# A change to a kernel

A Trainium2 kernel in raw Bass. Each change is traced through the code before it is run; then its result is given, and at the end why.

## The inputs

From the reference program:

~~~python
kernel_name = 'mk_adj_preln_d1_adj_r2_95023a'
_drawn_inputs = setup_inputs
def setup_inputs(seed: int=0):
    np.random.seed(seed)
    _w = jnp.asarray
    def _rec_inputs():
        import jax
        import jax.numpy as jnp
        _gk = jax.random.key(seed)
        x = -1.394e-06 + 0.9999 * jax.random.normal(jax.random.fold_in(_gk, 1), (4096, 256), jnp.float32)
        _a = jax.random.bernoulli(jax.random.fold_in(_gk, 2), 0.000976562, (4096, 4096))
        _a = jnp.logical_or(_a, jnp.swapaxes(_a, -1, -2))
        _a = jnp.logical_or(_a, jnp.eye(4096, dtype=bool))
        adj = _a
        return (x, adj)
    x, adj = _rec_inputs()
    def _L0_gnn_setup():
        import jax, jax.numpy as jnp
        import numpy as np
        import math
        N = 4096
        D_IN = 256
        LOCAL_D = 256
        GLOBAL_D = 256
        key = jax.random.key(seed)
        ks = jax.random.split(key, 16)
        s = 1.0 / math.sqrt(D_IN)
        adj = jax.random.bernoulli(ks[0], 0.01, (N, N))
        adj = adj | jnp.eye(N, dtype=bool)
        return {'adj_matrix': adj, 'x': jax.random.normal(ks[1], (N, D_IN), jnp.float32), 'masked_x': jax.random.normal(ks[2], (N, D_IN), jnp.float32), 'Wlq': jax.random.normal(ks[3], (D_IN, LOCAL_D), jnp.float32) * s, 'Wlk': jax.random.normal(ks[4], (D_IN, LOCAL_D), jnp.float32) * s, 'Wlv': jax.random.normal(ks[5], (D_IN, D_IN), jnp.float32) * s, 'blv': jax.random.normal(ks[6], (D_IN,), jnp.float32) * 0.01, 'Wgq': jax.random.normal(ks[7], (D_IN, GLOBAL_D), jnp.float32) * s, 'Wgk': jax.random.normal(ks[8], (D_IN, GLOBAL_D), jnp.float32) * s, 'Wgv': jax.random.normal(ks[9], (D_IN, D_IN), jnp.float32) * s, 'bgv': jax.random.normal(ks[10], (D_IN,), jnp.float32) * 0.01, 'Wes': jax.random.normal(ks[11], (D_IN, 1), jnp.float32) * s, 'Wev': jax.random.normal(ks[12], (D_IN, D_IN), jnp.float32) * s, 'bev': jax.random.normal(ks[13], (D_IN,), jnp.float32) * 0.01}
    _L0_gnn_all = _L0_gnn_setup()
    _L0_gnn_in = {k: v for k, v in _L0_gnn_all.items() if k in ('masked_x', 'Wlq', 'Wlk', 'Wlv', 'blv', 'Wgq', 'Wgk', 'Wgv', 'bgv', 'Wes', 'Wev', 'bev')}
    del _L0_gnn_all
    return {'x': x, 'adj': adj, 'L0_gnn_masked_x': _L0_gnn_in['masked_x'], 'L0_gnn_Wlq': _L0_gnn_in['Wlq'], 'L0_gnn_Wlk': _L0_gnn_in['Wlk'], 'L0_gnn_Wlv': _L0_gnn_in['Wlv'], 'L0_gnn_blv': _L0_gnn_in['blv'], 'L0_gnn_Wgq': _L0_gnn_in['Wgq'], 'L0_gnn_Wgk': _L0_gnn_in['Wgk'], 'L0_gnn_Wgv': _L0_gnn_in['Wgv'], 'L0_gnn_bgv': _L0_gnn_in['bgv'], 'L0_gnn_Wes': _L0_gnn_in['Wes'], 'L0_gnn_Wev': _L0_gnn_in['Wev'], 'L0_gnn_bev': _L0_gnn_in['bev']}
def setup_inputs(seed=0):
    import zlib
    import numpy as np
    out = dict(_drawn_inputs(seed))
    spreads = {}
    factors = {'L0_gnn_blv': 8.0,
     'L0_gnn_Wgq': 4.893,
     'L0_gnn_Wgk': 5.133,
     'L0_gnn_Wgv': 2.667,
     'L0_gnn_bgv': 8.0,
     'L0_gnn_bev': 64.0}
    for name, (base, spread) in spreads.items():
        noise = np.random.default_rng([zlib.crc32(name.encode()), seed]).standard_normal(out[name].shape)
        drawn = base * np.exp(spread * noise) if base else spread * noise
        out[name] = jnp.asarray(drawn.astype(out[name].dtype))
    for name, factor in factors.items():
        out[name] = (out[name] * factor).astype(out[name].dtype)
    return out
~~~

## The kernel

This version passes the check below. Parts that the changes do not touch are left out, as marked.

~~~python
from contextlib import ExitStack
import concourse.bass as bass
from concourse import mybir
P = 128
F32, F16, U8, I32 = mybir.dt.float32, mybir.dt.float16, mybir.dt.uint8, mybir.dt.int32
ALU, ACT = mybir.AluOpType, mybir.ActivationFunctionType
AX_X = mybir.AxisListType.X
BLOCK = 512
CPB = BLOCK // P
GROUP = 2 * BLOCK
CPG = GROUP // P
H_SCALE = 2.0 ** 10
Q_TOP = 2.0 ** 12
W_SCALE = 2.0 ** 14
V_SCALE = 2.0 ** 10
LN_P_SCALE = 10.397207708399179
EPS = 1e-5
MASKED = 1e9
TINY = 1e-18
def build(nc, x, adj, mxT, mx, WlqT, WlkT, Wlv, blv, WgqT, WgkT, Wgv, bgv, Wes, Wev, bev, out):
    N, D = x.shape
    T = N // P
    NB = N // BLOCK
    NG = N // GROUP
    DC = D // P
    NP = T // 2
    NPER = NP * NG
    PC = 12
    QH = 3
    LAG_E = 5
    LAG_V = 6
    NS = 5
    NPT = 3
    NBI = 3
    XG = 4
    LAST = 2 * NG * (NP - 1)
    END = LAST - 4
    SCALE = float(D) ** -0.5
# ... lines 39 to 44 left out
    with ExitStack() as ctx:
        def sb(name, shape, dt=F32):
            return ctx.enter_context(nc.sbuf_tensor(name, shape, dt))
        def psum(name, shape, dt=F32):
            return ctx.enter_context(nc.psum_tensor(name, shape, dt))
        def sem(name):
            return ctx.enter_context(nc.semaphore(name))
        ps_x = psum("ps_x", [P, 2, BLOCK])
        ps_v = psum("ps_v", [P, BLOCK])
        ps_w = psum("ps_w", [P, BLOCK])
        ps_u = psum("ps_u", [P, 2, 2 * D])
        ps_q = psum("ps_q", [P, 2, 2 * D])
# ... lines 57 to 62 left out
        hT = sb("hT", [P, T, 2 * DC, P], F16)
        hW = sb("hW", [P, NG, 3, 2, BLOCK], F16)
        v_rows = sb("v_rows", [P, T, 2 * D], F16)
        h_rows = v_rows
# ... lines 67 to 70 left out
        h32 = p_base[:, :].rearrange("p (g j d) -> p g j d", g=2, j=CPB)
# ... lines 72 to 75 left out
        bias = sb("bias", [P, NBI, 2, BLOCK])
# ... lines 77 to 95 left out
        q_hl = sb("q_hl", [P, 2, 7, P], F16)
        qT = sb("qT", [P, 2, 2 * 7, P], F16)
        xm = sb("xm", [P, 2, 2, D])
        wgv_sb = xm[:, 0]
        g_sb = xm[:, 1]
        t_sb = sb("t_sb", [P, 2, D])
        wlv_sb = t_sb[:, :]
        r_base = sb("r_base", [P, 2 * D])
        r12 = r_base[:, :].rearrange("p (t d) -> p t d", t=2)
# ... lines 105 to 118 left out
        ones32 = sb("ones32", [P, P])
        eps_sb = sb("eps_sb", [P, 1])
        xbarT = sb("xbarT", [P, DC])
        st6 = sb("st6", [P, XG, CPB, 6])
        mv = sb("mv", [P, XG, CPB, 2])
        sd = sb("sd", [P, XG, CPB])
        rs_h = sb("rs_h", [P, XG, CPB])
        nb_h = sb("nb_h", [P, XG, CPB])
# ... lines 127 to 131 left out
        rmax = sb("rmax", [P, 2])
        rclamp = sb("rclamp", [P, 2])
        rpow = sb("rpow", [P, 2])
        cq = sb("cq", [P, 2, 2])
# ... lines 136 to 163 left out
        s_x = [sem(f"s_x{i}") for i in range(XG)]
        s_hT = [sem(f"s_hT{i}") for i in range(NB)]
        s_qT = [sem(f"s_qT{i}") for i in range(2)]
# ... lines 167 to 175 left out
        s_const = sem("s_const")
        s_bn, s_mv, s_sd, s_rs, s_nb = (sem(n) for n in ("s_bn", "s_mv", "s_sd", "s_rs", "s_nb"))
        s_h, s_hhi, s_hlo = sem("s_h"), sem("s_hhi"), sem("s_hlo")
        s_x0_half, s_q0 = sem("s_x0_half"), sem("s_q0")
        s_mps, s_m = sem("s_mps"), sem("s_m")
        s_wtop, s_wsum, s_wcl, s_wscale, s_vunit, s_whi, s_wlo = (
            sem(n) for n in ("s_wtop", "s_wsum", "s_wcl", "s_wscale", "s_vunit", "s_whi", "s_wlo"))
# ... lines 183 to 185 left out
        s_q, s_rowscale, s_cq, s_invc, s_big, s_gsc = (
            sem(n) for n in ("s_q", "s_rowscale", "s_cq", "s_invc", "s_big", "s_gsc"))
        s_qf, s_qs, s_qhi, s_qlo = (sem(n) for n in ("s_qf", "s_qs", "s_qhi", "s_qlo"))
# ... lines 189 to 204 left out
        def plain(g, c, b, hl):
            return hT[:, (2 * g + b) * CPB:(2 * g + b + 1) * CPB, hl * DC + c, :]
        def mixed(g, f, hl):
            return hW[:, g, f, hl]
        A21, A22, A11, A12, S1, S2, S3, S4 = range(8)
        def ring(count, size):
            return 16 * (count // size + 1)
# ... lines 212 to 215 left out
        V_AT = {2: (0,), 3: (1, 2), 4: (3,), 5: (4, 5), 6: (6,), 7: (7, 8), 8: (9,), 9: tuple(range(10, 16))}
        BIAS_AT = {2: (0, 1), 3: (2,), 4: (3,), 5: (4,), 6: (5,), 7: (6,)}
        OUT_AT = {2: (0,), 3: (1,), 4: (2,), 5: (3,), 6: (4,)}
        X_AT = {1: (4, 5), 2: (6,), 3: (7,)}
        Q1_AT = 7
        HALVES = 3
        WARM = 9
        WARM_2 = 6
        VLAG = 1
        G_AT = 5
        G_COPY = 7
        V_G = max(n for n in range(sum(len(V_AT.get(b, ())) for b in range(G_AT + 1))) if n % 3 == 0)
        def rows_done(g):
            return g + 1 + min(g + 1, HALVES)
        def hT_full(k):
            return 32 if k < HALVES else 16
        def v_bank(n):
            return (ps_u[:, 1], ps_q[:, 1], ps_q[:, 0])[n % 3]
        def p_rows(u):
            if u < END:
                return p_hl[:, u % 2]
            k = (u - END) % 5
            return p_hl[:, k] if k < 2 else p_more[:, (2 * NPER - 3 + k - 2) % NBI]
# ... lines 239 to 242 left out
        def mx_home(n):
            return mx_homes[(n - QH) % 4]
        def scale_steps(n):
            return 3 * min(n, QH) + 5 * max(n - QH, 0)
        def t_rows(n):
            return end_rows[:, 0] if n == NP - 2 else t_sb[:, :, :]
        def turned(u):
            return (s_pT[u % NPT], ring(u, NPT)) if u < LAST else (s_pT_end[u - LAST], 16)
        @block.sync
        def _(sp):
            def load_x(g):
                if g >= XG:
                    sp.wait_ge(s_h, CPB * (g - XG + 1))
                    sp.wait_ge(s_bn, CPB * (g - XG + 1))
                if g == 0:
                    sp.dma_start(xg[:, 0, 0:2], x_groups[0][:, 0:2]).then_inc(s_x0_half, 16)
                    return
                sp.dma_start(xg[:, g % XG], x_groups[g]).then_inc(s_x[g % XG], 16)
            def transpose_h(g):
                if g < HALVES:
                    for i in range(2):
                        sp.wait_ge(s_hlo, 2 * g + i + 1)
                        k = g * CPB + 2 * i
                        sp.dma_start_transpose(hT[:, k:k + 2].rearrange("p k c q -> p (k c) q"),
                                               h_rows[:, k:k + 2].rearrange("p k d -> p (k d)")).then_inc(s_hT[g], 16)
                    return
                sp.wait_ge(s_hhi, rows_done(g))
                sp.wait_ge(s_hlo, rows_done(g))
                sp.dma_start_transpose(
                    hT[:, g * CPB:(g + 1) * CPB].rearrange("p k c q -> p (k c) q"),
                    h_rows[:, g * CPB:(g + 1) * CPB].rearrange("p k d -> p (k d)")).then_inc(s_hT[g], 16)
            def transpose_q(n):
                if n == 0:
                    sp.wait_ge(s_q0, 2)
                else:
                    sp.wait_ge(s_qlo, n)
                if n >= 2:
                    sp.wait_ge(s_p4, NG * (n - 1))
                    sp.wait_ge(s_p7, NG * (n - 1))
                if NG * n >= PC:
                    sp.dma_start_transpose(qT[:, n % 2], q_hl[:, :, :, :].rearrange("p a f d -> p (a f d)")
                                           ).then_inc(s_qT[n % 2], 16)
                else:
                    sp.dma_start_transpose(qT[:, n % 2, 0:8],
                                           q_hl[:, :, :, :].rearrange("p a f d -> p (a f d)")[:, 0:8 * P]
                                           ).then_inc(s_qT[n % 2], 16)
# ... lines 289 to 298 left out
            def load_adj(p):
                if p >= 2:
                    sp.wait_ge(s_bias, 2 * (p - 1))
                n, g = p // NG, p % NG
                sp.dma_start(adj8[:, p % 2], adj_pairs[n][:, :, g * GROUP:(g + 1) * GROUP]).then_inc(s_adj[p % 2], 16)
            def load_mxT_q(n):
                if n == 1:
                    sp.dma_start(mxT_f[:, :, :, :], mxT_pairs[n]).then_inc(s_mxq1, 16)
                    return
                if n >= 2:
                    sp.wait_ge(s_q, n)
                    sp.wait_ge(s_side, 1)
                sp.dma_start(mxT_q[:, :, :, :], mxT_pairs[n]).then_inc(s_mxq, 16)
# ... lines 312 to 333 left out
            def load_rows(n):
# ... lines 335 to 342 left out
                sp.dma_start(xm[:, 0], x_pairs[n]).then_inc(s_xm, 16)
                sp.dma_start(xm[:, 1], mx_pairs[n]).then_inc(s_xm, 16)
            def store(n):
                sp.wait_ge(s_fin, n + 1)
                sp.dma_start(out_pairs[n], t_rows(n)).then_inc(s_out, 16)
            def cols(w):
                return w.rearrange("(c p) d -> p c d", p=P)
            load_x(0)
            sp.dma_start(wq_t, cols(WlqT)).then_inc(s_wqk, 16)
            sp.dma_start(wk_t, cols(WlkT)).then_inc(s_wqk, 16)
            sp.dma_start(xg[:, 0, 2:4], x_groups[0][:, 2:4]).then_inc(s_x[0], 16)
            load_mxT_q(0)
            load_x(1)
            load_mxT_q(1)
            sp.dma_start(wlv_sb, cols(Wlv)).then_inc(s_wlv, 16)
            load_x(2)
            for g in range(NB):
                transpose_h(g)
                if g == 0:
                    transpose_q(0)
                    load_adj(0)
                    load_x(3)
                if g == 1:
                    load_adj(1)
                for k in X_AT.get(g, ()):
# ... lines 368 to 419 left out
        def _(pool):
            nc.gpsimd.memset(ones16[:, :], 1.0).then_inc(s_const, 1)
            nc.gpsimd.memset(ones32[:, :], 1.0).then_inc(s_const, 1)
            nc.gpsimd.memset(eps_sb[:, :], EPS / H_SCALE ** 2).then_inc(s_const, 1)
            def h_low(g):
                if g < HALVES:
                    for i in range(2):
                        pool.wait_ge(s_hhi, 2 * g + i + 1)
                        k = g * CPB + 2 * i
                        nc.gpsimd.tensor_tensor(h_rows[:, k:k + 2, D:2 * D], h32[:, g % 2, 2 * i:2 * i + 2],
                                                h_rows[:, k:k + 2, 0:D], ALU.subtract).then_inc(s_hlo, 1)
                    return
                pool.wait_ge(s_h, CPB * (g + 1))
                nc.gpsimd.tensor_copy(h_rows[:, g * CPB:(g + 1) * CPB, 0:D], h32[:, g % 2]).then_inc(s_hhi, 1)
                pool.wait_ge(s_hhi, rows_done(g))
                nc.gpsimd.tensor_tensor(h_rows[:, g * CPB:(g + 1) * CPB, D:2 * D], h32[:, g % 2],
                                        h_rows[:, g * CPB:(g + 1) * CPB, 0:D], ALU.subtract).then_inc(s_hlo, 1)
# ... lines 437 to 443 left out
            def split(src, hi, lo, done):
                pool.wait_ge(s_tw, step[0])
                nc.gpsimd.tensor_copy(hi, src).then_inc(s_tw, 1)
                step[0] += 1
                pool.wait_ge(s_tw, step[0])
                nc.gpsimd.tensor_tensor(lo, src, hi, ALU.subtract).then_inc(done, 1)
            def keys_t1(g):
                for b in (2 * g, 2 * g + 1):
                    pool.wait_ge(s_hT[b], hT_full(b))
                if g:
                    pool.wait_ge(s_t4, g)
                forms(twv[:, 0], plain(g, 0, 1, 0), plain(g, 0, 1, 1), ALU.add)
                forms(twv[:, 0], twv[:, 0], plain(g, 0, 0, 0), ALU.subtract)
# ... lines 457 to 545 left out
            pool.wait_ge(s_xm_end, 32)
            nc.gpsimd.tensor_tensor(edge_rows[:, 1], edge_rows[:, 1], edge_rows[:, 0], ALU.add).then_inc(s_rest_end, 1)
            pool.wait_ge(s_e_end, 2)
            nc.gpsimd.tensor_tensor(edge_rows[:, 0], end_rows[:, 3], edge_rows[:, 0], ALU.add).then_inc(s_rest_end, 1)
        @block.scalar
        def _(act):
            def h_deviation(g):
                b = g % XG
                act.wait_ge(s_mv, CPB * (g + 1))
                if g == 0:
                    act.wait_ge(s_const, 3)
                if g >= XG:
                    act.wait_ge(s_rs, g - XG + 1)
                nc.scalar.activation(sd[:, b], mv[:, b, :, 1], ACT.Sqrt, bias=eps_sb[:, 0:1],
                                     scale=1.0 / H_SCALE ** 2).then_inc(s_sd, 1)
            def h_apply(g):
                b = g % XG
                act.wait_ge(s_nb, g + 1)
                if g >= 2:
                    act.wait_ge(s_hlo, rows_done(g - 2))
                for j in range(CPB):
                    nc.scalar.activation(h32[:, g % 2, j], xg[:, b, j], ACT.Relu, bias=nb_h[:, b, j:j + 1],
                                         scale=rs_h[:, b, j:j + 1]).then_inc(s_h, 1)
                    if g < HALVES and j % 2:
                        h_high_half(g, j // 2)
            def h_high_half(g, i):
                act.wait_ge(s_h, CPB * g + 2 * i + 2)
                k = g * CPB + 2 * i
                nc.scalar.activation(h_rows[:, k:k + 2, 0:D], h32[:, g % 2, 2 * i:2 * i + 2], ACT.Copy
                                     ).then_inc(s_hhi, 1)
            def q_high_first():
                act.wait_ge(s_cq, 1)
                for t, at in ((0, A11), (1, A21)):
                    nc.scalar.activation(q4[:, 0, at:at + 2], ps_q[:, t, 0:D].rearrange("p (c d) -> p c d", c=DC),
                                         ACT.Copy, scale=cq[:, 0, t:t + 1]).then_inc(s_qf, 1)
            def q_keep():
                act.wait_ge(s_q, 2)
                nc.scalar.activation(f32q[:, 0:4].rearrange("p (t c) d -> p t c d", t=2)[:, ::-1],
                                     ps_u[:, 0].rearrange("p (t c d) -> p t c d", t=2, c=DC), ACT.Copy
                                     ).then_inc(s_qf, 1)
            def v_high(n):
                act.wait_ge(s_vp, n + 1)
# ... lines 588 to 590 left out
            def q_scale(n):
                act.wait_ge(s_cq, n + 1)
                act.wait_ge(s_gsc, n + 1)
                if n >= 2:
                    act.wait_ge(s_qlo, n - 1)
                for t, at in ((1, A21), (0, A11)):
                    rows = f32q[:, at:at + 2] if n == 1 else ps_q[:, t, 0:D].rearrange("p (c d) -> p c d", c=DC)
                    scale = cqs[:, t:t + 1] if n >= QH else cq[:, n % 2, t:t + 1]
                    nc.scalar.activation(f32q[:, at:at + 2], rows, ACT.Copy, scale=scale).then_inc(s_qf, 1)
            def weights_high():
                act.wait_ge(s_nscale, 1)
                act.wait_ge(s_gev, 5)
                nc.scalar.activation(m_hl[:, 0], mge[:, :, :], ACT.Copy, scale=nscale[:, 0:1]).then_inc(s_mwhi, 1)
            def wev_high():
                act.wait_ge(s_mwlo, 1)
                act.wait_ge(s_q, QH)
                nc.scalar.activation(wev_hl[:, 0], wev_sb[:, :, :], ACT.Copy, scale=nscale[:, 1:2]).then_inc(s_wvhi, 1)
            def mx_high(n):
                act.wait_ge(s_mscale, n - QH + 1)
                act.wait_ge(s_qT[(n - 1) % 2], ring(n - 1, 2))
                for t in range(2):
                    nc.scalar.activation(mx_rows[:, t], mx_rows[:, t], ACT.Copy, scale=mscale[:, t:t + 1]).then_inc(s_ms, 1)
                act.wait_ge(s_ms, 2 * (n - QH + 1))
                nc.scalar.activation(mx_hl[:, :, 0], mx_rows, ACT.Copy).then_inc(s_mhi, 1)
            def q_high(n):
                if n >= 1:
                    act.wait_ge(s_qT[(n - 1) % 2], ring(n - 1, 2))
                if NG * n >= PC:
                    act.wait_ge(s_qs, 4 * (n - PC // NG + 1))
                    nc.scalar.activation(q_hl[:, 0], f32q[:, 1:8], ACT.Copy).then_inc(s_qhi, 1)
                else:
                    act.wait_ge(s_qf, 2 * n + 3)
                    nc.scalar.activation(q4[:, 0], f32q[:, 0:4], ACT.Copy).then_inc(s_qhi, 1)
            q4 = q_hl[:, :, :, :].rearrange("p a f d -> p (a f d)")[:, 0:8 * P].rearrange("p (a f d) -> p a f d", a=2, d=P)
# ... lines 625 to 657 left out
            def p_high(u):
# ... lines 659 to 668 left out
                elif u >= 2:
                    act.wait_ge(*turned(u - 2))
                nc.scalar.activation(p_rows(u)[:, 0], s32[:, p % NS, t], ACT.Copy).then_inc(s_phi, 1)
            h_deviation(0)
            act.wait_ge(s_mps, 1)
            nc.scalar.activation(m_sb, ps_pro.rearrange("p (c d) -> p c d", c=DC), ACT.Copy,
                                 scale=SCALE).then_inc(s_m, 1)
            for g in range(NB):
                h_apply(g)
                if g + 1 < NB:
                    h_deviation(g + 1)
                if g == 0:
                    q_high_first()
                    q_keep()
                if g == 1:
                    act.wait_ge(s_wscale, 1)
                    nc.scalar.activation(w_hl[:, 0], wlv_sb, ACT.Copy, scale=w_scale[:, 0:1]).then_inc(s_whi, 1)
                if g == G_COPY:
                    act.wait_ge(s_mps, 2)
# ... lines 688 to 740 left out
        def _(pe):
# ... lines 742 to 750 left out
            def project(n, width):
                if n == 0:
                    pe.wait_ge(s_mxq, 16)
                elif n == 1:
                    pe.wait_ge(s_mxq1, 16)
                elif n == 2:
                    pe.wait_ge(s_mxq, 32)
                else:
                    pe.wait_ge(s_mT, 16 * (n - QH + 1))
                    if n == QH:
                        pe.wait_ge(s_mwlo, 1)
                if n >= 2:
                    pe.wait_ge(s_qf, 2 * n + 1)
                if n == 2:
                    pe.wait_ge(s_vlo, T // 2)
                    pe.wait_ge(s_gev, 4)
                if n >= 4:
                    pe.wait_ge(s_c2, 2 * (n - 3))
                if n >= QH:
                    split_product(n, m_hl, width).then_inc(s_q, 1)
                    return
                src = mxT_f if n == 1 else mxT_q
                for t in range(2):
                    for c in range(DC):
                        bank = ps_u[:, 0, t * D:(t + 1) * D] if n == 1 else ps_q[:, t, 0:width]
                        last = nc.tensor.matmul(bank, src[:, t, c], mge[:, c, 0:width], start=c == 0,
                                                stop=c == DC - 1)
                last.then_inc(s_q, 1)
            def side_scores():
                pe.wait_ge(s_gev, 4)
                pe.wait_ge(s_wgv, 32)
                for n, src in ((0, mxT_q), (1, mxT_f)):
# ... lines 783 to 787 left out
            def q_form(n, f, hl):
                if NG * n >= PC:
                    return qT[:, n % 2, hl * 7 + f - 1]
                return qT[:, n % 2, hl * 4 + f]
# ... lines 792 to 794 left out
                return nc.tensor.matmul(bank, q_form(n, f, 0), keys(0), start=False, stop=stop, skip_group_check=True)
            def classic(p, t, b):
                n, g = p // NG, p % NG
                if g == 0 and t == 0 and b == 0:
                    pe.wait_ge(s_qT[n % 2], ring(n, 2))
                if n == 0:
                    k = 2 * g + b
                    pe.wait_ge(s_hT[k], hT_full(k))
                bank, free, full = {(0, 0): (ps_w[:, :], s_o11, s_p2), (0, 1): (ps_v[:, :], s_o12, s_p3),
                                    (1, 0): (ps_x[:, 1], s_o21, s_p4), (1, 1): (ps_x[:, 0], s_o22, s_p7)}[t, b]
                if p >= 1:
                    pe.wait_ge(free, p)
                if p == 0 and t == 1 and b == 1:
                    pe.wait_ge(s_wcl, 1)
                half = (A21, A22) if t else (A11, A12)
                product(bank, n, g, half[0], lambda hl: plain(g, 0, b, hl), True, False)
                product(bank, n, g, half[1], lambda hl: plain(g, 1, b, hl), False, True).then_inc(full, 1)
            def p1(p):
                n, g = p // NG, p % NG
                if g == 0:
                    pe.wait_ge(s_qT[n % 2], ring(n, 2))
                if p == PC:
                    pe.wait_ge(s_o22, PC)
                elif p == PC + 1:
# ... lines 819 to 918 left out
            def v_product(n):
                if n == 0:
                    pe.wait_ge(s_wlo, 1)
                if n == V_G + 3:
                    pe.wait_ge(s_m, 2)
                if n >= 3:
                    pe.wait_ge(s_vlo, n - 2)
                k = n // 2
                pe.wait_ge(s_hT[k], hT_full(k))
                bank = v_bank(n)
                for j in range(2):
                    first = True
# ... lines 931 to 937 left out
            def mean_columns(g):
                pe.wait_ge(s_hhi, rows_done(g))
                pe.wait_ge(s_hlo, rows_done(g))
                if g == 0:
                    pe.wait_ge(s_qf, 3)
                for kc in range(g * CPB, (g + 1) * CPB):
                    for c in range(DC):
                        for hl in range(2):
                            at = hl * D + c * P
                            last = nc.tensor.matmul(ps_mean[:, c:c + 1], h_rows[:, kc, at:at + P], ones16[:, 0:1],
                                                    start=kc + c + hl == 0, stop=kc == T - 1 and hl == 1,
                                                    skip_group_check=True)
                if g == NB - 1:
                    last.then_inc(s_xbar, 1)
# ... lines 952 to 957 left out
            def keep_busy(count):
                for _ in range(count):
                    nc.tensor.matmul(ps_w[:, 0:P], ones32[:, :], ones32[:, :], start=True, stop=True)
            pe.wait_ge(s_const, 2)
            keep_busy(WARM)
            pe.wait_ge(s_wqk, 32)
            weight_product(wq_t, wk_t)
            for b in range(NB):
                if b == 0:
                    pe.wait_ge(s_m, 1)
                    project(0, D)
                    project(1, D)
                    pe.wait_ge(s_wtop, 1)
                    nc.tensor.matmul(ps_norm, ones32[:, :], w_top[:, :], start=True, stop=True).then_inc(s_wsum, 1)
                    mean_columns(0)
                    keep_busy(WARM_2)
                if b >= 1:
                    for t in range(2):
                        classic((b - 1) // 2, t, (b - 1) % 2)
                if b >= 2:
                    mean_columns(b - 1)
                for n in V_AT.get(b, ()):
# ... lines 980 to 1049 left out
                    project(n, D + 2)
        @block.vector
        def _(dve):
            def h_stats(g):
                b = g % XG
                if g:
                    dve.wait_ge(s_x[b], 16 * (g // XG + 1))
                for j in range(CPB):
                    if g == 0 and j == 0:
                        dve.wait_ge(s_x0_half, 16)
                    if g == 0 and j == 2:
                        dve.wait_ge(s_x[0], 16)
                    nc.vector.bn_stats(st6[:, b, j], xg[:, b, j]).then_inc(s_bn, 1)
                for j in range(CPB):
                    dve.wait_ge(s_bn, CPB * g + j + 1)
                    nc.vector.bn_aggr(mv[:, b, j], st6[:, b, j]).then_inc(s_mv, 1)
            def h_scales(g):
                b = g % XG
                dve.wait_ge(s_sd, g + 1)
                if g >= XG:
                    dve.wait_ge(s_h, CPB * (g - XG + 1))
                nc.vector.reciprocal(rs_h[:, b], sd[:, b]).then_inc(s_rs, 1)
                dve.wait_ge(s_rs, g + 1)
                dve.wait_ge(s_mv, CPB * (g + 1))
                nc.vector.scalar_tensor_tensor(nb_h[:, b], mv[:, b, :, 0], -1.0, rs_h[:, b], ALU.mult, ALU.mult
                                               ).then_inc(s_nb, 1)
            def q_rows(n):
                k = scale_steps(n)
                dve.wait_ge(s_q, n + 1)
                rows = ps_q[:, :, 0:D]
                if n == 1:
                    dve.wait_ge(s_qf, 3)
                    rows = f32q[:, 0:4].rearrange("p (t c) d -> p t (c d)", t=2)
                nc.vector.tensor_reduce(rmax[:, ::-1] if n == 1 else rmax[:, :], rows, AX_X, ALU.max,
                                        apply_absolute_value=True).then_inc(s_rowscale, 1)
                if n >= QH:
                    dve.wait_ge(s_mu, n - QH + 1)
# ... lines 1087 to 1292 left out
                    v_rows[:, 2 * n:2 * n + 2, D:2 * D], v_bank(n).rearrange("p (k d) -> p k d", k=2),
                    V_SCALE / (H_SCALE * W_SCALE), v_rows[:, 2 * n:2 * n + 2, 0:D], ALU.mult, ALU.subtract
                    ).then_inc(s_vlo, 1)
            def q_low_first(t):
                dve.wait_ge(s_qf, t + 1)
                at = (A11, A21)[t]
                nc.vector.scalar_tensor_tensor(
                    q4[:, 1, at:at + 2], ps_q[:, t, 0:D].rearrange("p (c d) -> p c d", c=DC), cq[:, 0, t:t + 1],
                    q4[:, 0, at:at + 2], ALU.mult, ALU.subtract).then_inc(s_q0, 1)
            q4 = q_hl[:, :, :, :].rearrange("p a f d -> p (a f d)")[:, 0:8 * P].rearrange("p (a f d) -> p a f d", a=2, d=P)
            def w_tops():
                dve.wait_ge(s_wlv, 16)
                nc.vector.tensor_reduce(w_top[:, :], wlv_sb.rearrange("p c d -> p (c d)"), AX_X, ALU.max,
                                        apply_absolute_value=True).then_inc(s_wtop, 1)
            def w_scales():
                dve.wait_ge(s_wsum, 1)
# ... lines 1309 to 1325 left out
                else:
                    out12(k // 2)
                    out22(k // 2)
            h_stats(0)
            h_scales(0)
            h_stats(1)
            q_rows(0)
            h_scales(1)
            q_low_first(0)
            q_low_first(1)
            w_tops()
            q_row_scales(0)
            h_stats(2)
            h_scales(2)
            w_scales()
            h_stats(3)
            h_scales(3)
            w_low()
# ... lines 1344 to 1500 left out
def kernel(x, adj, L0_gnn_masked_x, L0_gnn_Wlq, L0_gnn_Wlk, L0_gnn_Wlv, L0_gnn_blv, L0_gnn_Wgq, L0_gnn_Wgk,
# ... lines 1502 to 1506 left out
    N, D = mx.shape
# ... lines 1508 to 1526 left out
    args = [nc.dram_tensor(name, a.shape, mybir.dt.from_np(a.dtype), kind="ExternalInput").ap()
            for name, a in arrays.items()]
    args.append(nc.dram_tensor("out", (N, D), F32, kind="ExternalOutput").ap())
# ... lines 1530 to 1532 left out
~~~

## The check

Each version is built for the chip and then run in the instruction-level simulator with its race detector on. The run must end, and the outputs must be finite and agree with the reference within bounds. A version can fail by a data race, a semaphore race, a deadlock, NaN or inf, wrong values, a read of memory that it has not written, or a refusal by the build. The simulator fills memory that was never written with NaN and refuses most reads of bytes that still belong to an earlier tile.

## Change 1, to the kernel above

~~~diff
--- before.py
+++ after.py
@@ -98,6 +98,7 @@
         xm = sb("xm", [P, 2, 2, D])
         wgv_sb = xm[:, 0]
         g_sb = xm[:, 1]
+        ident = xm[:, 1, 0, 0:P]
         t_sb = sb("t_sb", [P, 2, D])
         wlv_sb = t_sb[:, :]
         r_base = sb("r_base", [P, 2 * D])
@@ -176,7 +177,8 @@
         s_const = sem("s_const")
         s_bn, s_mv, s_sd, s_rs, s_nb = (sem(n) for n in ("s_bn", "s_mv", "s_sd", "s_rs", "s_nb"))
         s_h, s_hhi, s_hlo = sem("s_h"), sem("s_hhi"), sem("s_hlo")
-        s_x0_half, s_q0 = sem("s_x0_half"), sem("s_q0")
+        s_x0_half, s_tr, s_thi, s_tlo = (sem(n) for n in ("s_x0_half", "s_tr", "s_thi", "s_tlo"))
+        s_qfirst, s_cq0, s_qtr, s_qthi, s_qtlo = (sem(n) for n in ("s_qfirst", "s_cq0", "s_qtr", "s_qthi", "s_qtlo"))
         s_mps, s_m = sem("s_mps"), sem("s_m")
         s_wtop, s_wsum, s_wcl, s_wscale, s_vunit, s_whi, s_wlo = (
             sem(n) for n in ("s_wtop", "s_wsum", "s_wcl", "s_wscale", "s_vunit", "s_whi", "s_wlo"))
@@ -219,6 +221,7 @@
         X_AT = {1: (4, 5), 2: (6,), 3: (7,)}
         Q1_AT = 7
         HALVES = 3
+        TP = 2
         WARM = 9
         WARM_2 = 6
         VLAG = 1
@@ -227,8 +230,19 @@
         V_G = max(n for n in range(sum(len(V_AT.get(b, ())) for b in range(G_AT + 1))) if n % 3 == 0)
         def rows_done(g):
             return g + 1 + min(g + 1, HALVES)
-        def hT_full(k):
-            return 32 if k < HALVES else 16
+        def keys_ready(k):
+            if k < TP:
+                return s_tlo, 2 * (k + 1)
+            return s_hT[k], 32 if k < HALVES else 16
+        def turn_bank(g, i):
+            return (ps_v[:, :], ps_w[:, :], ps_q[:, 0], ps_q[:, 1])[2 * g + i]
+        def turn_keys(g, i, hl):
+            k = g * CPB + 2 * i
+            return hT[:, k:k + 2, hl * DC:(hl + 1) * DC]
+        def q_ready(n):
+            return 16 * (n // 2 + n % 2)
+        def stat_step(g, i=0):
+            return i + 1 if g == 0 else g + 2
         def v_bank(n):
             return (ps_u[:, 1], ps_q[:, 1], ps_q[:, 0])[n % 3]
         def p_rows(u):
@@ -243,7 +257,7 @@
         def mx_home(n):
             return mx_homes[(n - QH) % 4]
         def scale_steps(n):
-            return 3 * min(n, QH) + 5 * max(n - QH, 0)
+            return 3 * min(n, 1) + 3 * min(n, QH) + 5 * max(n - QH, 0)
         def t_rows(n):
             return end_rows[:, 0] if n == NP - 2 else t_sb[:, :, :]
         def turned(u):
@@ -272,10 +286,7 @@
                     hT[:, g * CPB:(g + 1) * CPB].rearrange("p k c q -> p (k c) q"),
                     h_rows[:, g * CPB:(g + 1) * CPB].rearrange("p k d -> p (k d)")).then_inc(s_hT[g], 16)
             def transpose_q(n):
-                if n == 0:
-                    sp.wait_ge(s_q0, 2)
-                else:
-                    sp.wait_ge(s_qlo, n)
+                sp.wait_ge(s_qlo, n)
                 if n >= 2:
                     sp.wait_ge(s_p4, NG * (n - 1))
                     sp.wait_ge(s_p7, NG * (n - 1))
@@ -347,21 +358,20 @@
                 sp.dma_start(out_pairs[n], t_rows(n)).then_inc(s_out, 16)
             def cols(w):
                 return w.rearrange("(c p) d -> p c d", p=P)
-            load_x(0)
             sp.dma_start(wq_t, cols(WlqT)).then_inc(s_wqk, 16)
             sp.dma_start(wk_t, cols(WlkT)).then_inc(s_wqk, 16)
+            load_x(0)
             sp.dma_start(xg[:, 0, 2:4], x_groups[0][:, 2:4]).then_inc(s_x[0], 16)
             load_mxT_q(0)
             load_x(1)
             load_mxT_q(1)
             sp.dma_start(wlv_sb, cols(Wlv)).then_inc(s_wlv, 16)
             load_x(2)
+            load_x(3)
+            load_adj(0)
             for g in range(NB):
-                transpose_h(g)
-                if g == 0:
-                    transpose_q(0)
-                    load_adj(0)
-                    load_x(3)
+                if g >= TP:
+                    transpose_h(g)
                 if g == 1:
                     load_adj(1)
                 for k in X_AT.get(g, ()):
@@ -421,11 +431,18 @@
             nc.gpsimd.memset(ones16[:, :], 1.0).then_inc(s_const, 1)
             nc.gpsimd.memset(ones32[:, :], 1.0).then_inc(s_const, 1)
             nc.gpsimd.memset(eps_sb[:, :], EPS / H_SCALE ** 2).then_inc(s_const, 1)
+            pool.wait_ge(s_const, 2)
+            nc.gpsimd.affine_select(ident, ones32[:, :], pattern=[[-1, P]], compare_op=ALU.is_equal, fill=0.0, base=0,
+                                    channel_multiplier=1).then_inc(s_const, 1)
             def h_low(g):
                 if g < HALVES:
                     for i in range(2):
+                        pool.wait_ge(s_h, CPB * g + 2 * i + 2)
+                        if g == 0:
+                            pool.wait_ge(s_cq, 1)
+                        k = g * CPB + 2 * i
+                        nc.gpsimd.tensor_copy(h_rows[:, k:k + 2, 0:D], h32[:, g % 2, 2 * i:2 * i + 2]).then_inc(s_hhi, 1)
                         pool.wait_ge(s_hhi, 2 * g + i + 1)
-                        k = g * CPB + 2 * i
                         nc.gpsimd.tensor_tensor(h_rows[:, k:k + 2, D:2 * D], h32[:, g % 2, 2 * i:2 * i + 2],
                                                 h_rows[:, k:k + 2, 0:D], ALU.subtract).then_inc(s_hlo, 1)
                     return
@@ -449,7 +466,7 @@
                 nc.gpsimd.tensor_tensor(lo, src, hi, ALU.subtract).then_inc(done, 1)
             def keys_t1(g):
                 for b in (2 * g, 2 * g + 1):
-                    pool.wait_ge(s_hT[b], hT_full(b))
+                    pool.wait_ge(*keys_ready(b))
                 if g:
                     pool.wait_ge(s_t4, g)
                 forms(twv[:, 0], plain(g, 0, 1, 0), plain(g, 0, 1, 1), ALU.add)
@@ -549,38 +566,43 @@
             nc.gpsimd.tensor_tensor(edge_rows[:, 0], end_rows[:, 3], edge_rows[:, 0], ALU.add).then_inc(s_rest_end, 1)
         @block.scalar
         def _(act):
-            def h_deviation(g):
+            def h_deviation(g, i=0):
                 b = g % XG
-                act.wait_ge(s_mv, CPB * (g + 1))
-                if g == 0:
+                tiles = slice(2 * i, 2 * i + 2) if g == 0 else slice(0, CPB)
+                act.wait_ge(s_mv, CPB * g + tiles.stop)
+                if g == 0 and i == 0:
                     act.wait_ge(s_const, 3)
                 if g >= XG:
-                    act.wait_ge(s_rs, g - XG + 1)
-                nc.scalar.activation(sd[:, b], mv[:, b, :, 1], ACT.Sqrt, bias=eps_sb[:, 0:1],
+                    act.wait_ge(s_rs, stat_step(g - XG, 1))
+                nc.scalar.activation(sd[:, b, tiles], mv[:, b, tiles, 1], ACT.Sqrt, bias=eps_sb[:, 0:1],
                                      scale=1.0 / H_SCALE ** 2).then_inc(s_sd, 1)
-            def h_apply(g):
+            def h_apply(g, i=0):
                 b = g % XG
-                act.wait_ge(s_nb, g + 1)
+                act.wait_ge(s_nb, stat_step(g, i))
                 if g >= 2:
                     act.wait_ge(s_hlo, rows_done(g - 2))
-                for j in range(CPB):
+                if 2 <= g < TP + 2:
+                    act.wait_ge(s_tr, 2 * (g - 1))
+                for j in range(2 * i, 2 * i + 2) if g == 0 else range(CPB):
                     nc.scalar.activation(h32[:, g % 2, j], xg[:, b, j], ACT.Relu, bias=nb_h[:, b, j:j + 1],
                                          scale=rs_h[:, b, j:j + 1]).then_inc(s_h, 1)
-                    if g < HALVES and j % 2:
-                        h_high_half(g, j // 2)
-            def h_high_half(g, i):
-                act.wait_ge(s_h, CPB * g + 2 * i + 2)
-                k = g * CPB + 2 * i
-                nc.scalar.activation(h_rows[:, k:k + 2, 0:D], h32[:, g % 2, 2 * i:2 * i + 2], ACT.Copy
-                                     ).then_inc(s_hhi, 1)
-            def q_high_first():
-                act.wait_ge(s_cq, 1)
-                for t, at in ((0, A11), (1, A21)):
-                    nc.scalar.activation(q4[:, 0, at:at + 2], ps_q[:, t, 0:D].rearrange("p (c d) -> p c d", c=DC),
-                                         ACT.Copy, scale=cq[:, 0, t:t + 1]).then_inc(s_qf, 1)
+            def turn_high(g, i):
+                act.wait_ge(s_tr, 2 * g + i + 1)
+                nc.scalar.activation(turn_keys(g, i, 0), turn_bank(g, i).rearrange("p (k c q) -> p k c q", k=2, c=DC), ACT.Copy
+                                     ).then_inc(s_thi, 1)
+            def q_first(t):
+                act.wait_ge(*((s_cq, 1) if t else (s_cq0, 1)))
+                at = (A11, A21)[t]
+                nc.scalar.activation(f32q[:, at:at + 2], ps_q[:, t, 0:D].rearrange("p (c d) -> p c d", c=DC), ACT.Copy,
+                                     scale=cq[:, 0, t:t + 1]).then_inc(s_qf, 1)
+            def q_turn_high(t):
+                act.wait_ge(s_qtr, t + 1)
+                at = (A11, A21)[t]
+                nc.scalar.activation(qT[:, 0, at:at + 2], ps_u[:, 1, at * P:(at + 2) * P].rearrange("p (c q) -> p c q", c=DC),
+                                     ACT.Copy).then_inc(s_qthi, 1)
             def q_keep():
                 act.wait_ge(s_q, 2)
-                nc.scalar.activation(f32q[:, 0:4].rearrange("p (t c) d -> p t c d", t=2)[:, ::-1],
+                nc.scalar.activation(f32q[:, 4:8].rearrange("p (t c) d -> p t c d", t=2)[:, ::-1],
                                      ps_u[:, 0].rearrange("p (t c d) -> p t c d", t=2, c=DC), ACT.Copy
                                      ).then_inc(s_qf, 1)
             def v_high(n):
@@ -594,7 +616,7 @@
                 if n >= 2:
                     act.wait_ge(s_qlo, n - 1)
                 for t, at in ((1, A21), (0, A11)):
-                    rows = f32q[:, at:at + 2] if n == 1 else ps_q[:, t, 0:D].rearrange("p (c d) -> p c d", c=DC)
+                    rows = f32q[:, 4 + at:6 + at] if n == 1 else ps_q[:, t, 0:D].rearrange("p (c d) -> p c d", c=DC)
                     scale = cqs[:, t:t + 1] if n >= QH else cq[:, n % 2, t:t + 1]
                     nc.scalar.activation(f32q[:, at:at + 2], rows, ACT.Copy, scale=scale).then_inc(s_qf, 1)
             def weights_high():
@@ -607,14 +629,14 @@
                 nc.scalar.activation(wev_hl[:, 0], wev_sb[:, :, :], ACT.Copy, scale=nscale[:, 1:2]).then_inc(s_wvhi, 1)
             def mx_high(n):
                 act.wait_ge(s_mscale, n - QH + 1)
-                act.wait_ge(s_qT[(n - 1) % 2], ring(n - 1, 2))
+                act.wait_ge(s_qT[(n - 1) % 2], q_ready(n - 1))
                 for t in range(2):
                     nc.scalar.activation(mx_rows[:, t], mx_rows[:, t], ACT.Copy, scale=mscale[:, t:t + 1]).then_inc(s_ms, 1)
                 act.wait_ge(s_ms, 2 * (n - QH + 1))
                 nc.scalar.activation(mx_hl[:, :, 0], mx_rows, ACT.Copy).then_inc(s_mhi, 1)
             def q_high(n):
-                if n >= 1:
-                    act.wait_ge(s_qT[(n - 1) % 2], ring(n - 1, 2))
+                if n >= 2:
+                    act.wait_ge(s_qT[(n - 1) % 2], q_ready(n - 1))
                 if NG * n >= PC:
                     act.wait_ge(s_qs, 4 * (n - PC // NG + 1))
                     nc.scalar.activation(q_hl[:, 0], f32q[:, 1:8], ACT.Copy).then_inc(s_qhi, 1)
@@ -669,18 +691,28 @@
                 elif u >= 2:
                     act.wait_ge(*turned(u - 2))
                 nc.scalar.activation(p_rows(u)[:, 0], s32[:, p % NS, t], ACT.Copy).then_inc(s_phi, 1)
-            h_deviation(0)
+            h_deviation(0, 0)
+            h_apply(0, 0)
             act.wait_ge(s_mps, 1)
             nc.scalar.activation(m_sb, ps_pro.rearrange("p (c d) -> p c d", c=DC), ACT.Copy,
                                  scale=SCALE).then_inc(s_m, 1)
-            for g in range(NB):
+            h_deviation(0, 1)
+            turn_high(0, 0)
+            h_apply(0, 1)
+            q_first(0)
+            turn_high(0, 1)
+            q_first(1)
+            q_turn_high(0)
+            h_deviation(1)
+            q_turn_high(1)
+            for g in range(1, NB):
                 h_apply(g)
                 if g + 1 < NB:
                     h_deviation(g + 1)
-                if g == 0:
-                    q_high_first()
+                if g == 1:
                     q_keep()
-                if g == 1:
+                    turn_high(1, 0)
+                    turn_high(1, 1)
                     act.wait_ge(s_wscale, 1)
                     nc.scalar.activation(w_hl[:, 0], wlv_sb, ACT.Copy, scale=w_scale[:, 0:1]).then_inc(s_whi, 1)
                 if g == G_COPY:
@@ -775,7 +807,24 @@
                         bank = ps_u[:, 0, t * D:(t + 1) * D] if n == 1 else ps_q[:, t, 0:width]
                         last = nc.tensor.matmul(bank, src[:, t, c], mge[:, c, 0:width], start=c == 0,
                                                 stop=c == DC - 1)
+                    if n == 0 and t == 0:
+                        last.then_inc(s_qfirst, 1)
                 last.then_inc(s_q, 1)
+            def turn_half(g, i):
+                pe.wait_ge(s_h, CPB * g + 2 * i + 2)
+                bank = turn_bank(g, i)
+                for j in range(2):
+                    for c in range(DC):
+                        last = nc.tensor.matmul(bank[:, (j * DC + c) * P:(j * DC + c + 1) * P],
+                                                h32[:, g % 2, 2 * i + j, c * P:(c + 1) * P], ident, start=True, stop=True)
+                last.then_inc(s_tr, 1)
+            def turn_q(t):
+                pe.wait_ge(s_qf, t + 1)
+                at = (A11, A21)[t]
+                for c in range(DC):
+                    last = nc.tensor.matmul(ps_u[:, 1, (at + c) * P:(at + c + 1) * P], f32q[:, at + c], ident, start=True,
+                                            stop=True)
+                last.then_inc(s_qtr, 1)
             def side_scores():
                 pe.wait_ge(s_gev, 4)
                 pe.wait_ge(s_wgv, 32)
@@ -795,11 +844,13 @@
                 return nc.tensor.matmul(bank, q_form(n, f, 0), keys(0), start=False, stop=stop, skip_group_check=True)
             def classic(p, t, b):
                 n, g = p // NG, p % NG
-                if g == 0 and t == 0 and b == 0:
-                    pe.wait_ge(s_qT[n % 2], ring(n, 2))
+                if p == 0 and b == 0:
+                    pe.wait_ge(s_qtlo, t + 1)
+                elif g == 0 and t == 0 and b == 0:
+                    pe.wait_ge(s_qT[n % 2], q_ready(n))
                 if n == 0:
                     k = 2 * g + b
-                    pe.wait_ge(s_hT[k], hT_full(k))
+                    pe.wait_ge(*keys_ready(k))
                 bank, free, full = {(0, 0): (ps_w[:, :], s_o11, s_p2), (0, 1): (ps_v[:, :], s_o12, s_p3),
                                     (1, 0): (ps_x[:, 1], s_o21, s_p4), (1, 1): (ps_x[:, 0], s_o22, s_p7)}[t, b]
                 if p >= 1:
@@ -812,7 +863,7 @@
             def p1(p):
                 n, g = p // NG, p % NG
                 if g == 0:
-                    pe.wait_ge(s_qT[n % 2], ring(n, 2))
+                    pe.wait_ge(s_qT[n % 2], q_ready(n))
                 if p == PC:
                     pe.wait_ge(s_o22, PC)
                 elif p == PC + 1:
@@ -924,7 +975,7 @@
                 if n >= 3:
                     pe.wait_ge(s_vlo, n - 2)
                 k = n // 2
-                pe.wait_ge(s_hT[k], hT_full(k))
+                pe.wait_ge(*keys_ready(k))
                 bank = v_bank(n)
                 for j in range(2):
                     first = True
@@ -962,18 +1013,23 @@
             keep_busy(WARM)
             pe.wait_ge(s_wqk, 32)
             weight_product(wq_t, wk_t)
-            for b in range(NB):
-                if b == 0:
-                    pe.wait_ge(s_m, 1)
-                    project(0, D)
-                    project(1, D)
+            pe.wait_ge(s_const, 4)
+            turn_half(0, 0)
+            pe.wait_ge(s_m, 1)
+            project(0, D)
+            turn_half(0, 1)
+            turn_q(0)
+            turn_q(1)
+            project(1, D)
+            for b in range(1, NB):
+                for t in range(2):
+                    classic((b - 1) // 2, t, (b - 1) % 2)
+                if b == 1:
+                    turn_half(1, 0)
+                    turn_half(1, 1)
                     pe.wait_ge(s_wtop, 1)
                     nc.tensor.matmul(ps_norm, ones32[:, :], w_top[:, :], start=True, stop=True).then_inc(s_wsum, 1)
                     mean_columns(0)
-                    keep_busy(WARM_2)
-                if b >= 1:
-                    for t in range(2):
-                        classic((b - 1) // 2, t, (b - 1) % 2)
                 if b >= 2:
                     mean_columns(b - 1)
                 for n in V_AT.get(b, ()):
@@ -1050,36 +1106,57 @@
                     project(n, D + 2)
         @block.vector
         def _(dve):
-            def h_stats(g):
+            def h_stats(g, i=0):
                 b = g % XG
-                if g:
+                tiles = range(2 * i, 2 * i + 2) if g == 0 else range(CPB)
+                if g == 0 and i == 0:
+                    dve.wait_ge(s_x0_half, 16)
+                else:
                     dve.wait_ge(s_x[b], 16 * (g // XG + 1))
-                for j in range(CPB):
-                    if g == 0 and j == 0:
-                        dve.wait_ge(s_x0_half, 16)
-                    if g == 0 and j == 2:
-                        dve.wait_ge(s_x[0], 16)
+                for j in tiles:
                     nc.vector.bn_stats(st6[:, b, j], xg[:, b, j]).then_inc(s_bn, 1)
-                for j in range(CPB):
+                for j in tiles:
                     dve.wait_ge(s_bn, CPB * g + j + 1)
                     nc.vector.bn_aggr(mv[:, b, j], st6[:, b, j]).then_inc(s_mv, 1)
-            def h_scales(g):
+            def h_scales(g, i=0):
                 b = g % XG
-                dve.wait_ge(s_sd, g + 1)
+                tiles = slice(2 * i, 2 * i + 2) if g == 0 else slice(0, CPB)
+                dve.wait_ge(s_sd, stat_step(g, i))
                 if g >= XG:
                     dve.wait_ge(s_h, CPB * (g - XG + 1))
-                nc.vector.reciprocal(rs_h[:, b], sd[:, b]).then_inc(s_rs, 1)
-                dve.wait_ge(s_rs, g + 1)
-                dve.wait_ge(s_mv, CPB * (g + 1))
-                nc.vector.scalar_tensor_tensor(nb_h[:, b], mv[:, b, :, 0], -1.0, rs_h[:, b], ALU.mult, ALU.mult
-                                               ).then_inc(s_nb, 1)
+                nc.vector.reciprocal(rs_h[:, b, tiles], sd[:, b, tiles]).then_inc(s_rs, 1)
+                dve.wait_ge(s_rs, stat_step(g, i))
+                dve.wait_ge(s_mv, CPB * g + tiles.stop)
+                nc.vector.scalar_tensor_tensor(nb_h[:, b, tiles], mv[:, b, tiles, 0], -1.0, rs_h[:, b, tiles], ALU.mult,
+                                               ALU.mult).then_inc(s_nb, 1)
+            def turn_low(g, i):
+                dve.wait_ge(s_thi, 2 * g + i + 1)
+                nc.vector.tensor_tensor(turn_keys(g, i, 1), turn_bank(g, i).rearrange("p (k c q) -> p k c q", k=2, c=DC),
+                                        turn_keys(g, i, 0), ALU.subtract).then_inc(s_tlo, 1)
+            def q_first(t):
+                dve.wait_ge(*((s_q, 1) if t else (s_qfirst, 1)))
+                nc.vector.tensor_reduce(rmax[:, t:t + 1], ps_q[:, t, 0:D], AX_X, ALU.max, apply_absolute_value=True
+                                        ).then_inc(s_rowscale, 1)
+                dve.wait_ge(s_rowscale, 3 * t + 1)
+                nc.vector.tensor_scalar(rclamp[:, t:t + 1], rmax[:, t:t + 1], TINY, 2.0 / Q_TOP, ALU.max, ALU.mult
+                                        ).then_inc(s_rowscale, 1)
+                dve.wait_ge(s_rowscale, 3 * t + 2)
+                nc.vector.tensor_scalar(cq[:, 0, t:t + 1].bitcast(I32), rclamp[:, t:t + 1].bitcast(I32), 0x7F800000, 0x7F800000,
+                                        ALU.bitwise_and, ALU.bitwise_xor).then_inc(s_cq if t else s_cq0, 1)
+                nc.vector.tensor_scalar(rpow[:, t:t + 1].bitcast(I32), rclamp[:, t:t + 1].bitcast(I32), 0x7F800000, None,
+                                        ALU.bitwise_and).then_inc(s_rowscale, 1)
+            def q_turn_low(t):
+                dve.wait_ge(s_qthi, t + 1)
+                at = (A11, A21)[t]
+                nc.vector.tensor_tensor(qT[:, 0, 4 + at:6 + at], ps_u[:, 1, at * P:(at + 2) * P].rearrange("p (c q) -> p c q", c=DC),
+                                        qT[:, 0, at:at + 2], ALU.subtract).then_inc(s_qtlo, 1)
             def q_rows(n):
                 k = scale_steps(n)
                 dve.wait_ge(s_q, n + 1)
                 rows = ps_q[:, :, 0:D]
                 if n == 1:
                     dve.wait_ge(s_qf, 3)
-                    rows = f32q[:, 0:4].rearrange("p (t c) d -> p t (c d)", t=2)
+                    rows = f32q[:, 4:8].rearrange("p (t c) d -> p t (c d)", t=2)
                 nc.vector.tensor_reduce(rmax[:, ::-1] if n == 1 else rmax[:, :], rows, AX_X, ALU.max,
                                         apply_absolute_value=True).then_inc(s_rowscale, 1)
                 if n >= QH:
@@ -1293,13 +1370,6 @@
                     v_rows[:, 2 * n:2 * n + 2, D:2 * D], v_bank(n).rearrange("p (k d) -> p k d", k=2),
                     V_SCALE / (H_SCALE * W_SCALE), v_rows[:, 2 * n:2 * n + 2, 0:D], ALU.mult, ALU.subtract
                     ).then_inc(s_vlo, 1)
-            def q_low_first(t):
-                dve.wait_ge(s_qf, t + 1)
-                at = (A11, A21)[t]
-                nc.vector.scalar_tensor_tensor(
-                    q4[:, 1, at:at + 2], ps_q[:, t, 0:D].rearrange("p (c d) -> p c d", c=DC), cq[:, 0, t:t + 1],
-                    q4[:, 0, at:at + 2], ALU.mult, ALU.subtract).then_inc(s_q0, 1)
-            q4 = q_hl[:, :, :, :].rearrange("p a f d -> p (a f d)")[:, 0:8 * P].rearrange("p (a f d) -> p a f d", a=2, d=P)
             def w_tops():
                 dve.wait_ge(s_wlv, 16)
                 nc.vector.tensor_reduce(w_top[:, :], wlv_sb.rearrange("p c d -> p (c d)"), AX_X, ALU.max,
@@ -1326,17 +1396,24 @@
                 else:
                     out12(k // 2)
                     out22(k // 2)
-            h_stats(0)
-            h_scales(0)
+            h_stats(0, 0)
+            h_scales(0, 0)
+            h_stats(0, 1)
+            h_scales(0, 1)
+            turn_low(0, 0)
+            q_first(0)
+            q_first(1)
             h_stats(1)
-            q_rows(0)
+            turn_low(0, 1)
+            q_turn_low(0)
+            q_turn_low(1)
             h_scales(1)
-            q_low_first(0)
-            q_low_first(1)
             w_tops()
             q_row_scales(0)
             h_stats(2)
+            turn_low(1, 0)
             h_scales(2)
+            turn_low(1, 1)
             w_scales()
             h_stats(3)
             h_scales(3)
~~~

### Trace

1. The hunks in order.
- `ident = xm[:, 1, 0, 0:P]`: an fp32 view inside `g_sb`.
- Semaphores: `s_q0` goes; `s_tr, s_thi, s_tlo, s_qfirst, s_cq0, s_qtr, s_qthi, s_qtlo` arrive.
- `TP = 2`; `keys_ready`, `turn_bank` (ps_v, ps_w, ps_q[:,0], ps_q[:,1]), `turn_keys` (hT), `q_ready`, `stat_step`; `scale_steps` gains 3.
- Sync: `transpose_q(0)` and `transpose_h(0..1)` go; loads are reordered; `load_x(3)` and `load_adj(0)` come earlier.
- Pool: `affine_select` writes `ident` (s_const reaches 4); `h_low` does the high copy itself; `keys_t1` uses `keys_ready`.
- Scalar: halved `h_deviation` and `h_apply`; new `turn_high`, `q_first`, `q_turn_high`; `q_keep` moves to `f32q[:, 4:8]`; `q_ready` waits; new opening order.
- Tensor: `project` adds `s_qfirst`; new `turn_half`, `turn_q` (ps_u[:,1]); new waits in `classic`, `p1`, `v_product`; new opening order.
- Vector: halved stats and scales; new `turn_low`, `q_first`, `q_turn_low`; `q_low_first` goes; new order.

2. `s_const`. Increments: ones16 1, ones32 2, eps 3, ident 4. Pool waits for 2 before reading `ones32`. `act.wait_ge(s_const, 3)` is meant for eps, but ident now also increments the semaphore. The Trainium skill ("GPSIMD Engine Reference") has each Q7 core start the next instruction as soon as it finishes its share of the one before, and gives completion once all cores are done, so every core finishes its share of eps before its share of ident, and the value 3 belongs to eps. `pe.wait_ge(s_const, 4)` precedes the first read of `ident`. All four increments come from one engine.

3. Counts. `stat_step`: (0,0)=1, (0,1)=2, g=1 gives 3, g=7 gives 9, matching the order of increments on `s_sd`, `s_rs`, `s_nb`. For g=4, `stat_step(0, 1)`=2 covers both halves of slot 0; g=5 gives 3. `q_ready`: n=1 16, n=2 16, n=3 32, n=15 128; with `transpose_q(0)` gone, `s_qT[0]` first reaches 16 at n=2, which agrees. `scale_steps(1)`=6 equals two `q_first` calls with three `s_rowscale` increments each. `s_qf`: q_first 1, 2, q_keep 3, as before. `keys_ready`: k=0 s_tlo 2, k=1 s_tlo 4, k=2 s_hT 32, k=3 16. The counts agree.

4. Two increments on one matmul. In `project(0)`, `last.then_inc(s_qfirst, 1)` sits on the last matmul of t=0 and `last.then_inc(s_q, 1)` on that of t=1. They are different instructions.

5. Can the opening block for ever? PE: turn(0,0) needs s_h 2, given by `h_apply(0,0)`. ACT `turn_high(0,0)` needs s_tr 1; `h_apply(0,1)` needs s_nb 2, which DVE gives before `turn_low(0,0)`. DVE `q_first(1)` needs s_q 1 from `project(0)`, ahead of turn(0,1) on PE. ACT `q_first(0)`, `turn_high(0,1)`, `q_first(1)`, `q_turn_high(0)` need s_cq0, s_tr 2, s_cq 1, s_qtr 1, all produced by then. `h_deviation(1)` needs s_mv 8 from `h_stats(1)`, which precedes `turn_low(0,1)`. `q_turn_high(1)` then frees `q_turn_low(1)` and `h_scales(1)`. For g=1: ACT runs `h_apply(1)`, `h_deviation(2)` (s_mv 12; `h_stats(2)` comes before `turn_low(1,0)`), `q_keep`, `turn_high(1,*)`. PE passes `classic(0,1,0)` (its `s_wcl` wait is for b==1 only), turns (1,0), (1,1), then gives s_wsum for `w_scales`. No cycle appears in the printed lines; `q_row_scales(0)` is left out.

6. PSUM bank ps_u[:,1]. Shape `[P, 2, 512]` fp32 is 2 KiB per half, so `ps_u[:, 1]` is one bank on all 128 partitions. With A21=0 and A11=2:
- `turn_q(0)` writes columns 256:512 after `pe.wait_ge(s_qf, 1)`, then s_qtr=1.
- `q_turn_high(0)` on ACT reads 256:512 after s_qtr 1, then s_qthi=1.
- `turn_q(1)` writes columns 0:256 after `pe.wait_ge(s_qf, 2)`.
- `q_turn_low(0)` on DVE reads 256:512 after s_qthi 1.
- `q_turn_high(1)` on ACT reads 0:256 after s_qtr 2.

Is the PE write of `turn_q(1)` ordered against the ACT read of `q_turn_high(0)`? On ACT, `q_first(1)` raises s_qf to 2 and the next instruction is `q_turn_high(0)`, which waits only for s_qtr 1. PE starts `turn_q(1)` on that same s_qf 2 and has no wait on s_qthi. Neither side waits for the other. The columns are disjoint, but the Trainium skill ("PSUM — Partial Sum Buffer") states that two engines on one bank and quadrant at once collide even at different addresses, reads against reads included, and that guards go by bank. `q_turn_low(0)` is likewise unordered against `turn_q(1)` and against `q_turn_high(1)`: ACT reaches the latter after s_mv 12 is not needed and s_mv 8 is already met, with no wait on s_qtlo. This is a PSUM bank conflict that no line closes.

7. Banks ps_q[:,0] and ps_q[:,1]. DVE reduces ps_q[:,0] after s_qfirst while PE writes t=1 into ps_q[:,1], a different bank. ACT `q_first(t)` waits on s_cq0 or s_cq, which come after the DVE reduce through `s_rowscale`. `turn_half(1, i)` overwrites these banks after `turn_q(1)` waited s_qf 2, so the ACT reads are finished. `v_product(1)` in ps_q[:,1] follows `v_product(0)`, whose `keys_ready(0)` is s_tlo 2 only, but `classic(0, 0, 1)` at b=2 has already waited s_tlo 4. These are closed.

8. Banks ps_v and ps_w. `turn_half(0,0)` writes ps_v before `pe.wait_ge(s_m, 1)`; whether `ps_pro` aliases ps_v is defined in lines left out and is not judged. `turn_half(0,1)` writes ps_w after `keep_busy` on the same engine. `classic(0,0,0)` rewrites ps_w after s_tlo 2, which covers `turn_high(0,1)` through s_thi and `turn_low(0,1)`. `classic(0,0,1)` rewrites ps_v after s_tlo 4. ACT and DVE reads of a turn bank are ordered by s_thi.

9. SBUF reuse. `h32` slot g%2 is now read by PE: `h_apply(2)` waits s_tr 2 and `h_apply(3)` waits s_tr 4, which cover turns of g=0 and g=1. `qT[:, 0]` slots 0:4 come from ACT and 4:8 from DVE, matching `q_form` `hl * 4 + f`; `classic` waits s_qtlo t+1 for p=0. `q_scale(1)` overwrites `f32q[:, 0:4]`, read by `turn_q`; ACT has passed s_qtr 2 by then. `f32q[:, 4:8]` is written by `q_keep` before `q_rows(1)` (s_qf 3). `ident` lies in `g_sb` and `xm[:, 1]`; the printed G copy waits s_mps 2, from a PE product after the last turn, and the waits of `load_rows` are left out. The removed `h_high_half` increments of s_hhi are replaced one for one on Pool.

10. Legality. Matmuls take fp32 `h32`/`f32q` against fp32 `ident` into 128 columns of one bank with start and stop set. `turn_low` and `q_turn_low` take one PSUM input each. Pool touches no PSUM. Whether the builder accepts `affine_select` or `bitwise_xor` in this form the Trainium skill does not say.

11. Weighing. Counts and wait chains hold in the printed lines. The first fault is step 6: PE writing and ACT, then DVE, reading bank ps_u[:,1] with no order between them, on every schedule as a matter of dependencies and likely overlapping in time since s_qf 2 frees `turn_q(1)` at the end of the ACT instruction just before `q_turn_high(0)`. The doubt is whether the detector judges by bank or by bytes, as the columns are disjoint; by bytes the version would probably pass. The forecast is a PSUM bank conflict reported as a data race.

Verdict before the run: it fails with a data race (chance of passing: 27 in 100).

### Result

The version failed with a data race.

~~~text
PsumBankConflict: PSUM bank conflict (core 0): PE WRITE(ps_u) and the earlier Activation READ(ps_u) both use PSUM bank 5, partitions 0-31, and nothing orders them: the earlier instruction is Activation instruction #12 and engine PE is only synchronized with Activation instructions through #11.
Prior Instruction I-1515 : ACT Activation wait:S[s_qtr]>=1 out=[dt.float16@qT_set+256:[[3584, 128], [1, 256]]] in=[dt.float32@ps_u_set+768:[[1024, 128], [1, 256]], 0, 1, 0] func=ActivationFunctionType.Copy  update:S[s_qthi]++1
Current Instruction I-2944 :  PE Matmult wait:S[s_qf]>=2 out=[dt.float32@ps_u_set+512:[[1024, 128], [1, 128]]] in=[dt.float32@xm_set+512:[[1024, 128], [1, 128]], dt.float32@f32q_set:[[1024, 128], [1, 128]]] start_tensor_calc=True stop_tensor_calc=True tile_size=(128, 128) tile_position=(0, 0) 
~~~

## Trying a fix

Step 6 found this: the write `I-2944` in `ps_u` is `turn_q(1)`, released by `s_qf` 2; Activation read `I-1515` is `q_turn_high(0)`. A repair must put both column-256 readers before `turn_q(1)`. Waiting for `s_qtlo` 1 does so and also separates `q_turn_low(0)` from `q_turn_high(1)`.

~~~diff
--- before.py
+++ after.py
@@ -821,4 +821,6 @@
             def turn_q(t):
                 pe.wait_ge(s_qf, t + 1)
+                if t:
+                    pe.wait_ge(s_qtlo, 1)
                 at = (A11, A21)[t]
                 for c in range(DC):
~~~

`s_qtlo` 1 follows `s_qthi` 1, so both first-half reads precede `turn_q(1)`, and `s_qtr` 2 puts `q_turn_high(1)` after them. No cycle arises: DVE reaches `q_turn_low(0)` on `s_thi` 2 and `s_qthi` 1, both given before `turn_q(1)`. The second `s_qtlo` increment comes after this wait. `v_product(0)` follows `s_qtlo` 2. The remaining risk is a second fault in left-out lines, such as `q_row_scales` or `load_rows`. Chance of passing: 77 in 100.

The patched version deadlocked.

~~~text
DeadlockException: Deadlock detected!
simulate(): machine quiescent with 23 timeline(s) still parked — deadlock:
  core 0 I-108: parked on SemWait { wait: SyncWait { sync_type: semaphore, id: 189, ant_name: Some("s_qlo"), wait_mode: sem_ge_imm, wait_value: Some(1), wait_reg: None }, receive_overhead_ns: 0 }
  core 0 I-1626: parked on SemWait { wait: SyncWait { sync_type: semaphore, id: 185, ant_name: Some("s_gsc"), wait_mode: sem_ge_imm, wait_value: Some(2), wait_reg: None }, receive_overhead_ns: 8 }
  core 0 I-1627: parked on DeviceAcquire { device: Engine { engine: Activation, component: WAIT_STAGE }, role: OTHER, parts: DeviceParts { mask: 65535, mode: 0 } }
  core 0 I-1629: parked on DeviceAcquire { device: Engine { engine: Activation, component: WAIT_STAGE }, role: OTHER, parts: DeviceParts { mask: 65535, mode: 0 } }
[cut]
~~~

### A second try, on top of the first

The bank conflict is gone and the deadlock is another fault; the message is cut. ACT is parked on `s_gsc` 2, the `q_scale(1)` wait; it follows `s_cq` 2, so `q_rows(1)` has raised `s_cq`. SP's `s_qlo` 1 in `transpose_q(1)` only follows from that. The change replaces DVE's `q_rows(0)` with two `q_first` calls, which raise `s_rowscale`, `s_cq0` and `s_cq` but never `s_gsc`. Likely the left-out tail of `q_rows` raises `s_gsc` once per call: then `q_rows(1)` brings it to 1 where `n + 1` asks for 2. This repair supplies the missing count. Doing so in `q_first(1)` keeps every later wait valid; lowering the printed wait would leave left-out ones short. The spent `rmax` column can take the write.

~~~diff
--- before.py
+++ after.py
@@ -1148,4 +1148,6 @@
                 nc.vector.tensor_scalar(rpow[:, t:t + 1].bitcast(I32), rclamp[:, t:t + 1].bitcast(I32), 0x7F800000, None,
                                         ALU.bitwise_and).then_inc(s_rowscale, 1)
+                if t:
+                    nc.vector.tensor_copy(rmax[:, t:t + 1], rclamp[:, t:t + 1]).then_inc(s_gsc, 1)
             def q_turn_low(t):
                 dve.wait_ge(s_qthi, t + 1)
~~~

`s_gsc` gains one count before `q_rows(1)`, so `q_scale(1)` sees 2 and `s_qlo` follows. The copy reads `rclamp` after `s_rowscale` 5, which also ends the last read of `rmax`. The main risk is the inference: if `s_gsc` is raised elsewhere, the extra count releases ACT too early and gives a race, or leaves the deadlock. A value that `q_rows(0)` wrote in a left-out line may also be missing. Chance of passing: 42 in 100.

The patched version passed the check.

The pass confirms that the `s_qtlo` wait ends the bank conflict and that one more `s_gsc` count ends the deadlock; it was not run on a chip. That `q_rows` raises `s_gsc` in left-out lines was a guess, which the run supports without showing the line. What `s_gsc` guards at `n` = 0 is not printed either, so that the bare count may stand in for the lost one rests on the pass alone. Both faults are cured in the simulator. The first try's "must" is too strict: a separate bank would also have ended the conflict. Given up is the overlap of `turn_q(1)` with the readers of `turn_q(0)`; a separate bank for it, in writer and both readers, would keep that. The copy into `rmax` serves only to carry the count.

## Why change 1 failed

The rule that decides the conflict is by bank and quadrant, not by address; the Trainium skill, "PSUM — Partial Sum Buffer", states it. Before the change nothing turned queries through `ps_u[:, 1]`: `q_high_first` and `q_low_first` wrote `q_hl`, and a DMA transposed it.

The second fault is one of counting. A wait for `n + 1` on a semaphore raised once per `n` can be met only while every replaced call keeps its increment, or the waits are lowered to match. `q_first` took the place of `q_rows(0)` and raised no `s_gsc`; the original order most likely got that count from a left-out line of `q_rows`.

By the same page a chip raises a collision error and colliding readers mostly get wrong data when the accesses overlap; `s_qf` 2 frees `turn_q(1)` at the end of the Activation instruction just before `q_turn_high(0)`, whose own wait is for `s_qtr` 1, so overlap is likely (not run on a chip).

The trace in hindsight. Step 6 decided it. The result settles the doubt in step 11: the detector judges by bank, not bytes. That step's guess "by bytes the version would probably pass" does not hold up: with the conflict gone, the first try deadlocked on `s_gsc`. Step 3's "The counts agree" and step 11's "Counts and wait chains hold" never counted `s_gsc`; step 3 recounted `s_rowscale` without listing all increments that left with `q_rows(0)`, and step 5 looked for a block in the opening alone, while this one comes at `q_scale(1)`. The further pairs of step 6, `q_turn_low(0)` against `turn_q(1)` and `q_turn_high(1)`, were not reported; the patched version orders both. Steps 8 and 9 rested on the unprinted `ps_pro` and `load_rows`.

To carry over. When a change packs two matmul outputs into disjoint columns of one PSUM bank, check that any two accesses by different engines to the same bank and quadrant are ordered: the second write against every reader of the first, either way round, and the readers on different engines against each other. Otherwise give each output its own bank. When a change replaces a call, list every semaphore that the call raised and check that each still gets its count or that its waits are lowered to match.
